# Causal mask of key blocks 1 and 3 moved from GpSimd into the transposed-score matmuls, with the block order and the buffer budget adjusted

A Trainium2 kernel in Tile, reviewed for correctness before it was run.

## The reference

~~~python
import numpy as np
import jax
import jax.numpy as jnp
def _softmax(x, axis=-1):
    return jax.nn.softmax(x, axis=axis)
def _gelu(x):
    return jax.nn.gelu(x, approximate=True)
def _silu(x):
    return jax.nn.silu(x)
def _sigmoid(x):
    return jax.nn.sigmoid(x)
def _layernorm(x, axis=-1, eps=1e-05):
    m = jnp.mean(x, axis=axis, keepdims=True)
    v = jnp.var(x, axis=axis, keepdims=True)
    return (x - m) / jnp.sqrt(v + eps)
def _scatter_add(tgt, idx, src, axis=0):
    return tgt.at[idx].add(src)
def _segment_sum(src, seg, n):
    return jax.ops.segment_sum(src, seg, n)
kernel_name = 'mk_macaron_d1_jaxref_r8_867f2d'
def setup_inputs(seed: int=0):
    np.random.seed(seed)
    _w = jnp.asarray
    def _L0_attn_setup():
        import jax, jax.numpy as jnp
        import numpy as np
        B, L, D = (2, 256, 128)
        H, HD = (16, 64)
        LD = 32
        key = jax.random.key(seed)
        ks = jax.random.split(key, 6)
        s = lambda fan_in: 1.0 / np.sqrt(fan_in)
        x_bld = jax.random.normal(ks[0], (B, L, D), dtype=jnp.float32)
        Wq = jax.random.normal(ks[1], (D, H, HD), dtype=jnp.float32) * s(D)
        Wkv_down = jax.random.normal(ks[2], (D, LD), dtype=jnp.float32) * s(D)
        Wk_up = jax.random.normal(ks[3], (LD, H, HD), dtype=jnp.float32) * s(LD)
        Wv_up = jax.random.normal(ks[4], (LD, H, HD), dtype=jnp.float32) * s(LD)
        Wout = jax.random.normal(ks[5], (H, HD, D), dtype=jnp.float32) * s(H * HD)
        return {'x_bld': x_bld, 'Wq': Wq, 'Wkv_down': Wkv_down, 'Wk_up': Wk_up, 'Wv_up': Wv_up, 'Wout': Wout}
    _L0_attn_in = _L0_attn_setup()
    def _L0_ffn_setup():
        import jax, jax.numpy as jnp
        import numpy as np
        INT4_QMAX = 7.0
        def simulate_quantize_int4(w):
            scale = jnp.max(jnp.abs(w)) / INT4_QMAX
            q = jnp.clip(jnp.round(w / scale), -8.0, 7.0)
            return q * scale
        key = jax.random.key(seed)
        k_x, k_w, k_bias, k_a, k_b = jax.random.split(key, 5)
        d_in, features, rank = (128, 128, 16)
        x = jax.random.normal(k_x, (4, 1024, d_in), dtype=jnp.float32)
        kernel = jax.random.normal(k_w, (d_in, features), dtype=jnp.float32)
        bias = jax.random.normal(k_bias, (features,), dtype=jnp.float32)
        a = jax.random.normal(k_a, (d_in, rank), dtype=jnp.float32) * (1.0 / np.sqrt(d_in))
        b = jax.random.normal(k_b, (rank, features), dtype=jnp.float32) * 0.01
        return {'x': x, 'kernel': kernel, 'bias': bias, 'a': a, 'b': b}
    _L0_ffn_in = _L0_ffn_setup()
    _d = {'L0_attn_x_bld': _L0_attn_in['x_bld'], 'L0_attn_Wq': _L0_attn_in['Wq'], 'L0_attn_Wkv_down': _L0_attn_in['Wkv_down'], 'L0_attn_Wk_up': _L0_attn_in['Wk_up'], 'L0_attn_Wv_up': _L0_attn_in['Wv_up'], 'L0_attn_Wout': _L0_attn_in['Wout'], 'L0_ffn_kernel': _L0_ffn_in['kernel'], 'L0_ffn_bias': _L0_ffn_in['bias'], 'L0_ffn_a': _L0_ffn_in['a'], 'L0_ffn_b': _L0_ffn_in['b']}
    _x0 = _d['L0_attn_x_bld']
    _d['L0_attn_x_bld'] = jax.random.normal(jax.random.fold_in(jax.random.key(seed), 1), (16, 512, 128), dtype=_x0.dtype)
    del _x0
    return _d
def reference(L0_attn_x_bld, L0_attn_Wq, L0_attn_Wkv_down, L0_attn_Wk_up, L0_attn_Wv_up, L0_attn_Wout, L0_ffn_kernel, L0_ffn_bias, L0_ffn_a, L0_ffn_b):
    def _L0_attn_ref(x_bld, Wq, Wkv_down, Wk_up, Wv_up, Wout):
        import jax, jax.numpy as jnp
        import numpy as np
        B, L, D = (2, 256, 128)
        H, HD = (16, 64)
        LD = 32
        q_blhd = jnp.einsum('bld,dhk->blhk', x_bld, Wq)
        latent_bll = jnp.einsum('bld,dc->blc', x_bld, Wkv_down)
        k_blhd = jnp.einsum('blc,chk->blhk', latent_bll, Wk_up)
        v_blhd = jnp.einsum('blc,chk->blhk', latent_bll, Wv_up)
        attn = jnp.einsum('bqhd,bkhd->bhqk', q_blhd, k_blhd) / jnp.sqrt(jnp.asarray(HD, dtype=x_bld.dtype))
        l = x_bld.shape[1]
        mask = (jnp.arange(l)[None, :] <= jnp.arange(l)[:, None])[None, None]
        neg_inf = jnp.finfo(attn.dtype).min
        attn = jax.nn.softmax(jnp.where(mask, attn, neg_inf), axis=-1)
        y_blhd = jnp.einsum('bhqk,bkhd->bqhd', attn, v_blhd)
        return jnp.einsum('bqhd,hdo->bqo', y_blhd, Wout)
    def _L0_ffn_ref(x, kernel, bias, a, b):
        import jax, jax.numpy as jnp
        import numpy as np
        INT4_QMAX = 7.0
        def simulate_quantize_int4(w):
            scale = jnp.max(jnp.abs(w)) / INT4_QMAX
            q = jnp.clip(jnp.round(w / scale), -8.0, 7.0)
            return q * scale
        w = simulate_quantize_int4(kernel)
        y = jnp.einsum('bsd,df->bsf', x, w) + bias
        lora = jnp.einsum('bsr,rf->bsf', jnp.einsum('bsd,dr->bsr', x, a), b)
        return y + lora
    x = L0_attn_x_bld
    x = x + 0.5 * _L0_ffn_ref(_layernorm(x, axis=-1), L0_ffn_kernel, L0_ffn_bias, L0_ffn_a, L0_ffn_b)
    x = x + _L0_attn_ref(_layernorm(x, axis=-1), L0_attn_Wq, L0_attn_Wkv_down, L0_attn_Wk_up, L0_attn_Wv_up, L0_attn_Wout)
    x = x + 0.5 * _L0_ffn_ref(_layernorm(x, axis=-1), L0_ffn_kernel, L0_ffn_bias, L0_ffn_a, L0_ffn_b)
    return x
_drawn_inputs = setup_inputs
def setup_inputs(seed=0):
    import zlib
    import numpy as np
    out = dict(_drawn_inputs(seed))
    spreads = {}
    factors = {'L0_ffn_a': 8.0, 'L0_ffn_b': 8.0}
    for name, (base, spread) in spreads.items():
        noise = np.random.default_rng([zlib.crc32(name.encode()), seed]).standard_normal(out[name].shape)
        drawn = base * np.exp(spread * noise) if base else spread * noise
        out[name] = jnp.asarray(drawn.astype(out[name].dtype))
    for name, factor in factors.items():
        out[name] = (out[name] * factor).astype(out[name].dtype)
    return out
~~~

## The kernel before

This version passed the check below.

~~~python
import math
from collections import deque
from contextlib import ExitStack
import concourse.bass as bass
import concourse.tile as tile
from concourse import bass_isa, mybir
from concourse.bass import ts
from concourse.masks import make_causal_mask, make_identity
from concourse._compat import with_exitstack
F32 = mybir.dt.float32
BF16 = mybir.dt.bfloat16
AF = mybir.ActivationFunctionType
ALU = mybir.AluOpType
AX = mybir.AxisListType
PSUM = bass.MemoryType.PSUM
P = 128
EPS = 1e-5
MASK = -1e30
ROUND = 12582912.0
@with_exitstack
def macaron_kernel(
    ctx: ExitStack,
    tc: tile.TileContext,
    x: bass.AP,
    wq_t: bass.AP,
    wkv: bass.AP,
    wk_t: bass.AP,
    wv_t: bass.AP,
    wout: bass.AP,
    ffn_w: bass.AP,
    ffn_bias: bass.AP,
    ffn_a_t: bass.AP,
    ffn_b: bass.AP,
    out: bass.AP,
):
    nc = tc.nc
    B, L, D = x.shape
    LD = wkv.shape[1]
    R = ffn_b.shape[0]
    HD = 64
    H = wq_t.shape[0] // HD
    NT = L // P
    NW = H * HD // P
    HG = P // LD
    NG = H // HG
    assert D == P and NT * P == L and L <= 512 and HG == 4 and H % HG == 0
    scale = HD**-0.5
    assert scale == 0.125
    const = ctx.enter_context(tc.tile_pool(name="const", bufs=1))
    small = ctx.enter_context(tc.tile_pool(name="small", bufs=6))
    io = ctx.enter_context(tc.tile_pool(name="io", bufs=3))
    act2 = ctx.enter_context(tc.tile_pool(name="act2", bufs=2))
    probs = ctx.enter_context(tc.tile_pool(name="probs", bufs=2))
    dram = ctx.enter_context(tc.tile_pool(name="dram", bufs=4, space=bass.MemoryType.DRAM))
    ps_t = ctx.enter_context(tc.tile_pool(name="ps_t", bufs=4, space=PSUM))
    ps_s = ctx.enter_context(tc.tile_pool(name="ps_s", bufs=2, space=PSUM))
    def bank(name):
        return ps_t.tile([P, 512], F32, tag="tx", name=name)
    def two_banks(name):
        return ps_s.tile([P, 2, 512], F32, tag="sx", name=name)
    between = deque()
    def take(name):
        return between.popleft()(name) if between else bank(name)
    ctx.enter_context(tc.manual_schedule())
    nc.scalar.preload_act_table_set("natural_log_exp_and_others")
    def load_x(b):
        x_sb = io.tile([P, NT, D], F32, tag="x", name=f"x_{b}")
        nc.sync.dma_start(x_sb, x[b].rearrange("(t p) d -> p t d", p=P))
        return x_sb
    def load_blocks(src, name):
        z = act2.tile([P, L // LD, LD], F32, tag=f"z_{name[0]}", name=f"z_{name}", bufs=2 if name[0] == "a" else 1)
        for j in range(HG):
            nc.sync.dma_start(
                z[ts(j, LD), :, :], src.rearrange("(n r) d -> r n d", r=LD)[:, :, ts(j, LD)]
            )
        return z
    xs, zs = {0: load_x(0)}, {0: None}
    w_sb = const.tile([P, D], F32, tag="w_sb", name="w_sb")
    nc.scalar.dma_start(w_sb, ffn_w)
    a_sb = const.tile([R, D], F32, tag="a_sb", name="a_sb")
    nc.scalar.dma_start(a_sb, ffn_a_t)
    b_sb = const.tile([R, D], F32, tag="b_sb", name="b_sb")
    nc.scalar.dma_start(b_sb, ffn_b)
    bias_sb = const.tile([P, D], F32, tag="bias_sb", name="bias_sb")
    nc.scalar.dma_start(bias_sb, ffn_bias.partition_broadcast(P))
    wkv_sb = const.tile([P, LD], F32, tag="wkv_sb", name="wkv_sb")
    nc.scalar.dma_start(wkv_sb, wkv)
    def load_heads(src, n, name):
        t = const.tile([P, NW, n], F32, tag=name, name=name)
        nc.sync.dma_start(t, src.rearrange("(t p) n -> p t n", p=P))
        return t
    wq_sb = load_heads(wq_t, D, "wq_sb")
    wk_sb = load_heads(wk_t, LD, "wk_sb")
    xs[1] = load_x(1)
    zs[1] = load_blocks(x[1], "a1")
    wv_sb = load_heads(wv_t, LD, "wv_sb")
    wo_sb = load_heads(wout, D, "wo_sb")
    ident = const.tile([P, P], F32, tag="ident", name="ident")
    make_identity(nc, ident)
    ones_f = const.tile([P, P], F32, tag="ones_f", name="ones_f")
    nc.vector.memset(ones_f, 1.0)
    terms = []
    for k in range(2):
        t3 = const.tile([P, NT, P], BF16, tag=f"terms{k}", name=f"terms{k}")
        nc.vector.memset(t3, 0.0)
        terms.append(t3)
    ones_u = const.tile([P, 2, P], BF16, tag="ones_u", name="ones_u")
    eps = const.tile([P, 1], F32, tag="eps", name="eps")
    nc.vector.memset(eps, EPS)
    centre = const.tile([P, P], F32, tag="centre", name="centre")
    nc.vector.tensor_scalar(centre, ident, -1.0 / D, None, ALU.add)
    ident_b = const.tile([P, P], BF16, tag="ident_b", name="ident_b")
    nc.vector.tensor_copy(ident_b, ident)
    eye_b = const.tile([P, LD], BF16, tag="eye_b", name="eye_b")
    for h in range(HG):
        rows = slice(h * LD, (h + 1) * LD)
        nc.vector.tensor_copy(eye_b[rows, :], ident[rows, ts(h, LD)])
    eye2_b = const.tile([P, 2, LD], BF16, tag="eye2_b", name="eye2_b")
    for k in range(2):
        nc.vector.tensor_copy(eye2_b[:, k, :], eye_b)
    for u in range(2):
        pick = const.tile([P, 1], F32, tag=f"pick{u}", name=f"pick{u}")
        nc.vector.tensor_reduce(pick, ident.rearrange("p (h c) -> p c h", c=LD)[:, 3 * u : 3 * u + 3, :], AX.XY, ALU.max)
        nc.vector.tensor_scalar(ones_u[:, u, :], ones_f, pick, None, ALU.mult)
    mask_w = const.tile([P, NT, P], BF16, tag="mask_w", name="mask_w")
    nc.gpsimd.memset(mask_w, 0.0)
    def masks():
        for h in range(HG):
            rows = slice(h * LD, (h + 1) * LD)
            nc.gpsimd.affine_select(
                mask_w[rows, :, :], mask_w[rows, :, :], pattern=[[-LD, NT], [1, P]],
                compare_op=ALU.is_ge, fill=MASK, base=0, channel_multiplier=-1,
            )
    def keep_clock(n):
        idle = bank("idle")
        for _ in range(n):
            nc.tensor.matmul(idle[:, :P], lhsT=ident, rhs=ident, start=True, stop=True)
    def split(v, n, name):
        c = const.tile([P, n], F32, tag=f"{name}_c", name=f"{name}_c")
        hi = const.tile([P, n], F32, tag=f"{name}_hi", name=f"{name}_hi")
        lo = const.tile([P, n], F32, tag=f"{name}_lo", name=f"{name}_lo")
        nc.vector.tensor_scalar(c, v, 4097.0, None, ALU.mult)
        nc.vector.tensor_tensor(hi, c, v, ALU.subtract)
        nc.vector.tensor_tensor(hi, c, hi, ALU.subtract)
        nc.vector.tensor_tensor(lo, v, hi, ALU.subtract)
        return hi, lo
    def divisor(den, name):
        rden = const.tile([P, 1], F32, tag=f"{name}_r", name=f"{name}_r")
        nc.vector.reciprocal(rden, den)
        nden = const.tile([P, 1], F32, tag=f"{name}_n", name=f"{name}_n")
        nc.vector.tensor_scalar(nden, den, -1.0, None, ALU.mult)
        return (rden, *split(nden, 1, f"{name}_sd"))
    def divide(num, den, n, name):
        rden, d_hi, d_lo = den
        q = const.tile([P, n], F32, tag=f"{name}_q", name=f"{name}_q")
        nc.vector.tensor_scalar(q, num, rden, None, ALU.mult)
        q_hi, q_lo = split(q, n, f"{name}_sq")
        rest = const.tile([P, n], F32, tag=f"{name}_e", name=f"{name}_e")
        nc.vector.scalar_tensor_tensor(rest, q_hi, d_hi, num, ALU.mult, ALU.add)
        nc.vector.scalar_tensor_tensor(rest, q_hi, d_lo, rest, ALU.mult, ALU.add)
        nc.vector.scalar_tensor_tensor(rest, q_lo, d_hi, rest, ALU.mult, ALU.add)
        nc.vector.scalar_tensor_tensor(rest, q_lo, d_lo, rest, ALU.mult, ALU.add)
        nc.vector.scalar_tensor_tensor(q, rest, rden, q, ALU.mult, ALU.add)
        return q
    seven = const.tile([P, 1], F32, tag="seven", name="seven")
    nc.vector.memset(seven, 7.0)
    seven = divisor(seven, "qs")
    w_eff = const.tile([P, D], F32, tag="w_eff", name="w_eff")
    def largest_of_rows():
        wmax = const.tile([P, 1], F32, tag="wmax", name="wmax")
        nc.vector.tensor_reduce(wmax, w_sb, AX.X, ALU.max, apply_absolute_value=True)
        return wmax
    def largest_weight(wmax):
        tp = take("wmax_t")
        nc.tensor.transpose(tp[:1, :P], wmax, ident)
        top = const.tile([1, 1], F32, tag="wtop", name="wtop")
        nc.vector.tensor_reduce(top, tp[:1, :P], AX.X, ALU.max)
        row = const.tile([1, P], F32, tag="wrow", name="wrow")
        nc.vector.tensor_scalar(row, ones_f[:1, :], top, None, ALU.mult)
        tp = take("wrow_t")
        nc.tensor.transpose(tp[:, :1], row, ident[:1, :1])
        wmax_all = const.tile([P, 1], F32, tag="wmax_all", name="wmax_all")
        nc.vector.tensor_copy(wmax_all, tp[:, :1])
        return wmax_all
    def quantised(qscale, ab):
        quant = divide(w_sb, divisor(qscale, "qw"), D, "qw")
        nc.vector.tensor_scalar(quant, quant, ROUND, -ROUND, ALU.add, ALU.add)
        nc.vector.tensor_scalar(quant, quant, 7.0, -8.0, ALU.min, ALU.max)
        nc.vector.tensor_scalar(quant, quant, qscale, None, ALU.mult)
        nc.vector.tensor_tensor(w_eff, ab[:, :D], quant, ALU.add)
        nc.vector.tensor_scalar(w_eff, w_eff, 0.5, None, ALU.mult)
    w_mid = const.tile([P, D], F32, tag="w_mid", name="w_mid")
    def centred():
        mid = take("w_mid_ps")
        nc.tensor.matmul(mid[:, :D], lhsT=centre, rhs=w_eff, start=True, stop=True)
        nc.vector.tensor_copy(w_mid, mid[:, :D])
    wqk = const.tile([P, NW, 2, LD], F32, tag="wqk", name="wqk")
    wqk_flat = wqk.rearrange("p t r c -> p (t r c)")
    wqk_raw = act2.tile([P, L], F32, tag="osb", name="wqk_raw", bufs=4)[:, : NW * 2 * LD].rearrange(
        "p (t r c) -> p t r c", r=2, c=LD)
    wqk_ps = two_banks("wqk_ps")
    def query_weights():
        for t in range(NW):
            for r in range(2):
                rows = slice(r * HD, (r + 1) * HD)
                nc.tensor.matmul(
                    wqk_ps[:, r, ts(t, LD)], lhsT=wq_sb[rows, t, :], rhs=wk_sb[rows, t, :],
                    start=True, stop=True,
                )
    def query_weights_out():
        for r in range(2):
            nc.scalar.activation(
                wqk_raw[:, :, r, :], wqk_ps[:, r, : NW * LD].rearrange("p (t c) -> p t c", c=LD), AF.Copy, scale=scale
            )
    def centred_query_weights():
        mid = bank("wqk_mid")
        product(mid, centre, wqk_raw.rearrange("p t r c -> p (t r c)"))
        nc.scalar.copy(wqk_flat, mid)
    wvo = const.tile([P, NG, D], F32, tag="wvo", name="wvo")
    def value_weights():
        for r in range(2):
            rows = slice(r * HD, (r + 1) * HD)
            acc = take(f"wvo_ps{r}")
            for g in range(NG):
                for j in range(r, HG, 2):
                    nc.tensor.matmul(
                        acc[ts(j, LD), ts(g, D)], lhsT=wv_sb[rows, (g * HG + j) // 2, :],
                        rhs=wo_sb[rows, (g * HG + j) // 2, :], start=True, stop=True,
                    )
            for j in range(r, HG, 2):
                nc.vector.tensor_copy(
                    wvo[ts(j, LD), :, :], acc[ts(j, LD), : NG * D].rearrange("p (g d) -> p g d", d=D)
                )
            yield
    wkv4 = const.tile([P, HG, LD], F32, tag="wkv4", name="wkv4")
    wkv4_flat = wkv4.rearrange("p j c -> p (j c)")
    def latent_weights():
        mid = bank("wkv_mid")[:, :LD]
        nc.tensor.matmul(mid, lhsT=centre, rhs=wkv_sb, start=True, stop=True)
        nc.scalar.copy(wkv4, mid.unsqueeze(1).to_broadcast([P, HG, LD]))
    bias_bc = bias_sb.unsqueeze(1).to_broadcast([P, NT, D])
    COLUMNS = {"c": 0, "b": NT, "a": 2 * NT}
    def ln_tile(name):
        return {
            "name": name,
            "stats": small.tile([P, 3 * NT, nc.vector.BN_STATS_DIM], F32, tag="stats", name=f"st_{name}", bufs=4),
            "mv": small.tile([P, 3 * NT, 2], F32, tag="mv", name=f"mv_{name}", bufs=4),
            "y": small.tile([P, 3 * NT], F32, tag="y", name=f"y_{name}", bufs=4),
            "e": small.tile([P, 3 * NT], F32, tag="e", name=f"e_{name}", bufs=4),
            "r": small.tile([P, 3 * NT], F32, tag="r", name=f"r_{name}", bufs=4),
        }
    def ln_stats(src, ln, what, blocks):
        c = COLUMNS[what]
        for t in blocks:
            nc.vector.bn_stats(ln["stats"][:, c + t, :], src[:, t, :])
        for t in blocks:
            nc.vector.bn_aggr(ln["mv"][:, c + t, :], ln["stats"][:, c + t, :])
    def columns(ln, whats):
        c = [COLUMNS[w] for w in whats]
        cols = slice(min(c), max(c) + NT)
        return [ln[k][:, cols] for k in ("y", "e", "r")] + [ln["mv"][:, cols, 1]]
    def ln_rstd(ln, whats):
        y, _, _, var = columns(ln, whats)
        nc.scalar.activation(y, var, AF.Ln, bias=eps)
        nc.scalar.activation(y, y, AF.Exp, scale=-0.5)
    def ln_newton(ln, whats):
        y, e, r, var = columns(ln, whats)
        nc.vector.scalar_tensor_tensor(e, var, EPS, y, ALU.add, ALU.mult)
        nc.vector.scalar_tensor_tensor(e, e, -0.5, y, ALU.mult, ALU.mult)
        nc.vector.scalar_tensor_tensor(r, e, 1.5, y, ALU.add, ALU.mult)
    def rstd(ln, what, t):
        return ln["r"][:, COLUMNS[what] + t : COLUMNS[what] + t + 1]
    def ln_scale(src, name, ln):
        xn = act2.tile([P, NT, D], F32, tag="xn", name=f"xn_{name}")
        for t in range(NT):
            nc.scalar.activation(xn[:, t, :], src[:, t, :], AF.Copy, scale=rstd(ln, "b", t))
        return xn
    def by_way_of_dram(src, name):
        there = dram.tile([L, D], F32, tag=f"blocks_{name[0]}", name=f"blocks_{name}", bufs=2)
        nc.sync.dma_start(there.rearrange("(t p) d -> p t d", p=P), src)
        return load_blocks(there, name)
    def turn_blocks(z, name, tag):
        xt = act2.tile([P, L], F32, tag=tag, name=f"{tag}_{name}")
        nc.vector.transpose(xt, z.rearrange("p n c -> p (n c)"))
        return xt
    def turn(src, name, tag):
        tp = take(f"tp_{name}")
        for t in range(NT):
            nc.tensor.transpose(tp[:, ts(t, P)], src[:, t, :], ident)
        xt = act2.tile([P, L], F32, tag=tag, name=f"{tag}_{name}")
        nc.scalar.copy(xt, tp[:, :L])
        return xt
    def with_bias(src, name, engine):
        xb = act2.tile([P, NT, D], F32, tag="xb", name=f"xb_{name}")
        engine.tensor_tensor(xb, src, bias_bc, ALU.add)
        return xb
    def product(dst, w, mv, start=True, stop=True):
        for h in range(HG):
            nc.tensor.matmul(
                dst[ts(h, LD), :], lhsT=w[:, ts(h, LD)], rhs=mv, start=start, stop=stop, skip_group_check=True
            )
    def ffn(xt, ln, xb, name, tag, bufs):
        fp = take(f"fp_{name}").rearrange("p (t d) -> p t d", d=D)
        for t in range(NT):
            product(fp[:, t, :], xt[:, ts(t, P)], w_mid)
        dst = io.tile([P, NT, D], F32, tag=tag, name=f"{tag}_{name}", bufs=bufs)
        for t in range(NT):
            nc.vector.scalar_tensor_tensor(
                dst[:, t, :], fp[:, t, :], rstd(ln, name[0], t), xb[:, t, :], ALU.mult, ALU.add
            )
        return dst
    lns = {}
    def ln_of(what, b):
        w = b + {"c": 2, "b": -1, "a": -2}[what]
        if w not in lns:
            lns[w] = ln_tile(f"w{w}")
        return lns[w]
    def normalised(w):
        whats = [k for k, b in (("c", w - 2), ("b", w + 1), ("a", w + 2)) if 0 <= b < (B - 2 if k == "c" else B)]
        ln_rstd(lns[w], whats)
        yield
        ln_newton(lns[w], whats)
        yield
    def front(b, st):
        x_sb, z = xs.pop(b), zs.pop(b)
        na, nb = f"a{b}", f"b{b}"
        la = ln_of("a", b) if b > 1 else st["first"]
        lb = ln_of("b", b) if b > 0 else st["first_b"]
        if b + 2 < B:
            xs[b + 2] = load_x(b + 2)
        if 0 < b < B - 1:
            zs[b + 1] = load_blocks(x[b + 1], f"a{b + 1}")
        ln_stats(x_sb, la, "a", (0, 1))
        yield
        ln_stats(x_sb, la, "a", (2, 3))
        yield
        xt = turn_blocks(z, na, "xt_a") if b else turn(x_sb, na, "xt_a")
        yield
        xb = with_bias(x_sb, na, nc.gpsimd if b > 1 else nc.vector)
        yield
        x1 = st["x1"] = ffn(xt, la, xb, na, "x1", 6)
        yield
        ln_stats(x1, lb, "b", (0, 1))
        yield
        ln_stats(x1, lb, "b", (2, 3))
        yield
        xn = ln_scale(x1, nb, lb)
        if b:
            z = by_way_of_dram(xn, nb)
        yield
        xnt = turn_blocks(z, nb, "xnt_b") if b else turn(xn, nb, "xnt_b")
        yield
        mp = take(f"kt_ps_{b}")
        product(mp[:, :L], wkv4_flat, xnt)
        kt = st["kt"] = act2.tile([P, L], F32, tag="kt", name=f"kt_{b}", bufs=3)
        nc.vector.tensor_copy(kt, mp[:, :L])
        def query(g):
            mp = take(f"qt_ps_{b}_{g}")
            product(mp, wqk_flat[:, ts(g, P)], xnt)
            if g % 2 == 0:
                st["qt", g] = act2.tile([P, 2, L], F32, tag="qt", name=f"qt_{b}_{g}", bufs=4)
            nc.scalar.copy(st["qt", g - g % 2][:, g % 2, :], mp)
        query(0)
        yield
        query(1)
        yield
        mp = take(f"lat_ps_{b}")[:, : NT * LD].rearrange("p (t c) -> p t c", c=LD)
        for t in range(NT):
            nc.tensor.transpose(mp[:, t, :], kt[:LD, ts(t, P)], ident[:LD, :LD])
        lat = st["lat"] = act2.tile([P, NT, LD], F32, tag="lat", name=f"lat_{b}", bufs=3)
        nc.vector.tensor_copy(lat, mp)
        yield
        query(2)
        yield
        query(3)
        yield
    FRONT_STEPS = (-19.5, -18.5, -14.5, -15, -14.25, -13.5, -12.5, -5, -3, -2.25, -1, 0.75, 3, 4)
    TAIL_STEPS = (1.75, 2.5, 2.75, 3.5, 4, 6, 6.75)
    NORMALISED_STEPS = (4, 4.5)
    def tail(b, st, late=False):
        x2 = io.tile([P, NT, D], F32, tag="x2", name=f"x2_{b}")
        nm = f"c{b}"
        ln = ln_tile(nm) if late else ln_of("c", b)
        for half in (0, 1):
            yp = take(f"yp_{b}_{half}")[:, : 2 * D]
            for t in (0, 1):
                for g in range(NG):
                    product(yp[:, ts(t, D)], st["ot"][:, g, ts(2 * half + t, P)], wvo[:, g, :],
                            t == 0 and g == 0, g == NG - 1)
            nc.vector.tensor_tensor(
                x2[:, ts(half, 2), :], yp.rearrange("p (t d) -> p t d", d=D), st["x1"][:, ts(half, 2), :], ALU.add
            )
            if half and not late:
                z = by_way_of_dram(x2, nm)
            yield
            ln_stats(x2, ln, "c", (2 * half, 2 * half + 1))
            yield
        if late:
            xt = turn(x2, nm, "xt_c")
            yield
            ln_rstd(ln, "c")
            yield
            ln_newton(ln, "c")
        xb = with_bias(x2, nm, nc.gpsimd)
        yield
        if not late:
            xt = turn_blocks(z, nm, "xt_c")
            yield
        x3 = ffn(xt, ln, xb, nm, "x3", 3)
        nc.sync.dma_start(out[b].rearrange("(t p) d -> p t d", p=P), x3)
        yield
    STEP = ((0, 0), (1, 0), (2, 0), (1, 1), (0, 1))
    T_BLOCKS = (((0, 0, 512, 0),), ((3, 384, 128, 0), (1, 128, 384, P)))
    def s_parts(sc, st, g, kind, u, pair):
        small_, large = [], []
        diag = (sc[:, :, 384:].unsqueeze(2), sc[:, :, 256:].rearrange("p k (d n) -> p k d n", d=2),
                sc.rearrange("p k (u n) -> p k u n", u=2)[:, :, :, P:])[kind]
        for s in range(NT):
            for k in range(2):
                rows = ts(2 * pair + k, LD)
                small_.append((diag[:, k, :, ts(s, LD)], mask_w[rows, s, :],
                               eye2_b[rows, : diag.shape[2], :], s == 0, False))
        for i, v, col in (((3, u, 0),), ((2, u, 0), (0, u, 384)), ((1, 0, 0), (1, 1, 256)))[kind]:
            n = (i + 1) * P
            for k in range(2):
                rows = ts(2 * pair + k, LD)
                large.append((sc[:, k, col : col + n], st["qt", g][rows, v, ts(i, P)], st["kt"][rows, :n],
                              False, True))
        return small_, large
    def t_parts(sc, st, g, kind, u, pair):
        small_, large = [], []
        for k in range(2):
            h = 2 * pair + k
            rows = ts(h, LD)
            tx = sc[k]
            if kind < 2:
                for n_, (j, q0, n, col) in enumerate(T_BLOCKS[kind]):
                    small_.append((tx[:, col : col + n], ones_u[h * LD : h * LD + 6, u, :],
                                   st["rows", g][h * LD : h * LD + 6, q0 : q0 + n], False, True))
                    large.append((tx[:, col : col + n], st["kt"][rows, ts(j, P)],
                                  st["qt", g][rows, u, q0 : q0 + n], n_ == 0, False))
            else:
                both = tx.rearrange("p (b u n) -> p u b n", b=2, u=2)
                for v in range(2):
                    small_.append((both[:, v], ones_u[h * LD : h * LD + 6, v, :],
                                   st["rows", g][h * LD : h * LD + 6, 256:].rearrange("p (b n) -> p b n", b=2),
                                   False, True))
                large.append((both, st["kt"][rows, ts(2, P)],
                              st["qt", g][rows, :, 256:].rearrange("p u (b n) -> p u b n", b=2), True, False))
        half = len(small_) // 2
        small_ = [x for two in zip(small_[:half], small_[half:]) for x in two]
        half = len(large) // 2
        return [x for two in zip(large[:half], large[half:]) for x in two], small_
    def probabilities(st, g, kind):
        if ("pt", kind, g) not in st:
            st["pt", kind, g] = probs.tile(
                [P, 4, HG, P], F32, tag=f"pt{kind}", name=f"pt{kind}_{st['b']}_{g}", bufs=1 if kind == 2 else 2
            )
        return st["pt", kind, g]
    def merge(*streams):
        at = [0.0] * len(streams)
        streams = [deque(seq) for seq in streams]
        while any(streams):
            k = min((k for k in range(len(streams)) if streams[k]), key=lambda k: at[k])
            for _ in range(2):
                dst, w, mv, first, last = streams[k].popleft()
                nc.tensor.matmul(dst, lhsT=w, rhs=mv, start=first, stop=last, skip_group_check=True)
            at[k] += math.prod(mv.shape[1:]) * (1 if mv.dtype == BF16 else 4)
    def find_maxima(sx, st, g, kind, u, pair):
        if ("nmax", g) not in st:
            st["nmax", g] = small.tile([P, NT, HG, 2], F32, tag="nmax", name=f"nmax_{st['b']}_{g}")
        nmax = st["nmax", g]
        heads = ts(pair, 2)
        if kind < 2:
            for i, col in (((3, 0),), ((2, 0), (0, 384)))[kind]:
                nc.vector.tensor_reduce(
                    nmax[:, i, heads, u], sx[:, :, col : col + (i + 1) * P], AX.X, ALU.max, negate=True
                )
        else:
            nc.vector.tensor_reduce(
                nmax[:, 1, heads, :], sx.rearrange("p k (u n) -> p k u n", u=2), AX.X, ALU.max, negate=True
            )
    def exponentials(tx, st, g, kind, u, pair):
        pt = probabilities(st, g + (u if kind < 2 else 0), kind)
        if isinstance(tx, list):
            for k in range(2):
                nc.scalar.activation(
                    pt[:, :, 2 * pair + k, :], tx[k].rearrange("p (b n) -> p b n", n=P), AF.Exp
                )
        else:
            nc.scalar.activation(
                pt[:, :, ts(pair, 2), :].rearrange("p b k n -> p k b n"),
                tx.rearrange("p k (b n) -> p k b n", n=P), AF.Exp,
            )
    def zeros(st, g, kind, u, heads=slice(0, 4)):
        pt = st["pt", kind, g + (u if kind < 2 else 0)]
        diag = pt[:, : (1 if kind == 0 else 2), heads].rearrange("p b k n -> p (b k) n")
        nc.gpsimd.affine_select(
            diag, diag, pattern=[[0, diag.shape[1]], [1, P]], compare_op=ALU.is_ge,
            fill=0.0, base=0, channel_multiplier=-1,
        )
    def burst(n, s_at, t_at):
        s_kind, t_kind = STEP[n % 5], STEP[(n - LAG) % 5]
        ss, tt, s_seq, t_seq = [], [], [], []
        for k in range(2):
            if t_at:
                tt.append([bank(f"tx_{t_at[0]['b']}_{t_at[1]}_{n}") for _ in range(2)])
                t_seq.append(sum(t_parts(tt[k], *t_at, *t_kind, k), []))
            ss.append(two_banks(f"sx_{s_at[0]['b']}_{s_at[1]}_{n}"))
            s_seq.append(sum(s_parts(ss[k], *s_at, *s_kind, 1 - k), []))
        if t_at:
            merge(t_seq[0] + s_seq[1], s_seq[0] + t_seq[1])
        else:
            merge(s_seq[0])
            merge(s_seq[1])
        for k in range(2):
            find_maxima(ss[k], *s_at, *s_kind, 1 - k)
            if t_at:
                exponentials(tt[k], *t_at, *t_kind, k)
        if n % STEPS == STEPS - 1:
            maxima(*s_at)
        if t_at:
            zeros(*t_at, *t_kind)
    def late_burst(t_at, i, apart=True):
        t_kind = STEP[i]
        name = f"tx_late{i}"
        tt = [[bank(name), bank(name)] if apart else two_banks(name), two_banks(name)]
        merge(*(sum(t_parts([tt[k][:, j, :] for j in range(2)] if k or not apart else tt[k], *t_at, *t_kind, k), [])
                for k in range(2)))
        for k in range(2):
            exponentials(tt[k], *t_at, *t_kind, k)
            if i == 4:
                zeros(*t_at, *t_kind, ts(k, 2))
        if i < 4:
            zeros(*t_at, *t_kind)
    def maxima(st, g):
        t3 = terms[g // 2 % 2].rearrange("p i (h c) -> p (i h) c", c=LD)
        left = st["nmax", g].rearrange("p i h u -> p (i h) u")
        term = [t3[:, :, r : r + 4 : 3] for r in range(3)]
        rests = [small.tile([P, NT * HG, 2], F32, tag=f"rest{r}", name=f"rest{r}_{st['b']}_{g}") for r in range(2)]
        nc.gpsimd.tensor_copy(term[0], left)
        nc.gpsimd.tensor_tensor(rests[0], left, term[0], ALU.subtract)
        nc.gpsimd.tensor_copy(term[1], rests[0])
        nc.gpsimd.tensor_tensor(rests[1], rests[0], term[1], ALU.subtract)
        nc.gpsimd.tensor_copy(term[2], rests[1])
    def maxima_t(st, g):
        tp = take(f"mt_{st['b']}_{g}")
        for i in range(NT):
            product(tp[:, ts(i, P)], terms[g // 2 % 2][:, i, :], ident_b)
        rows = st["rows", g] = act2.tile([P, L], BF16, tag="rows", name=f"rows_{st['b']}_{g}", bufs=2)
        nc.scalar.copy(rows, tp)
    def add_01(st, g, k):
        if k == 0:
            st["b01", g] = probs.tile([P, 3, HG, P], F32, tag="b01", name=f"b01_{st['b']}_{g}")
        flat = [t.rearrange("p b k n -> p (b k n)")[:, ts(k, 6 * P)] for t in (
            st["b01", g], st["pt", 0, g][:, 1:], st["pt", 1, g][:, 1:])]
        nc.gpsimd.tensor_tensor(*flat, ALU.add)
    def add_2(st, g, u):
        b01 = st["b01", g + u][:, 1]
        nc.gpsimd.tensor_tensor(b01, b01, st["pt", 2, g][:, u], ALU.add)
    def add_23(st, g, u):
        both = st["b23", g + u] = probs.tile([P, HG, P], F32, tag="b23", name=f"b23_{st['b']}_{g + u}")
        nc.gpsimd.tensor_tensor(both, st["pt", 2, g][:, 2 + u], st["pt", 1, g + u][:, 0], ALU.add)
    def blocks(dst, w, tile_, start=False):
        for h in range(HG):
            mv = tile_[:, :, h, :]
            nc.tensor.matmul(
                dst[ts(h, LD), :].rearrange("p (b n) -> p b n", n=P), lhsT=w[h] if isinstance(w, list) else w,
                rhs=mv, start=start, stop=True, skip_group_check=True,
            )
    def of_group(st, g, u):
        return st["pt", 2, g].rearrange("p (b u) k n -> p u b k n", u=2)[:, u]
    def values(st, g, u, o_ps=None):
        keep, o_ps = o_ps is not None, o_ps or take(f"o_{st['b']}_{g + u}")
        p0, p1, lat = st["pt", 0, g + u], st["pt", 1, g + u], st["lat"]
        blocks(o_ps, lat[:, 0, :], p0, start=True)
        blocks(o_ps[:, P:], lat[:, 1, :], p1[:, 1:])
        blocks(o_ps[:, 256:], lat[:, 2, :], of_group(st, g, u))
        blocks(o_ps[:, 384:], lat[:, 3, :], p1[:, :1])
        if not keep:
            st["osb", g + u] = act2.tile([P, L], F32, tag="osb", name=f"osb_{st['b']}_{g + u}", bufs=4)
            nc.scalar.copy(st["osb", g + u], o_ps)
    def sum_products(st, g, u, s_ps):
        g1, w = g + u, ones_f[:, :LD]
        blocks(s_ps[:, :P], w, st["pt", 0, g1][:, :1], start=True)
        blocks(s_ps[:, P:], w, st["b01", g1])
        blocks(s_ps[:, 384:], w, st["b23", g1].unsqueeze(1))
    def sums(st, g, u):
        b, g1 = st["b"], g + u
        s_ps = take(f"s_{b}_{g1}")
        sum_products(st, g, u, s_ps)
        ssb = act2.tile([P, L], F32, tag="ssb", name=f"ssb_{b}_{g1}", bufs=3)
        nc.scalar.copy(ssb, s_ps)
        sums_d = dram.tile([HG, L], F32, tag="sums", name=f"sums_{b}_{g1}")
        for h in range(HG):
            nc.sync.dma_start(sums_d[h : h + 1], ssb[h * LD : h * LD + 1, :])
        st["sums", g1] = small.tile([P, HG * L // P], F32, tag="sum", name=f"sum_{b}_{g1}")
        nc.sync.dma_start(st["sums", g1], sums_d.rearrange("h n -> (h n)").rearrange("(p n) -> p n", p=P))
    def late_outputs(st, g, u, half, bank, keys_0):
        p0, p1 = st["pt", 0, g + u], st["pt", 1, g + u]
        if keys_0:
            parts = [(p0[:, 2 * half : 2 * half + 2], 0, 0)]
        elif half == 0:
            parts = [(p1[:, 1:2], 1, P)]
        else:
            parts = [(p1[:, 2:], 1, 0), (of_group(st, g, u), 2, 0), (p1[:, :1], 3, P)]
        for col in (256, 0):
            for n_, (tile_, j, q) in enumerate(parts):
                blocks(bank[:, col + q : col + q + P * tile_.shape[1]], ones_f[:, :LD] if col else st["lat"][:, j, :],
                       tile_, start=not keys_0 and col > 0 and n_ == 0)
    def divided(dst, out_, sums_):
        rec = act2.tile([P, L], F32, tag="ssb", name="late", bufs=3)[:, : dst.shape[1]]
        nc.vector.reciprocal(rec, sums_)
        nc.vector.tensor_tensor(dst, out_, rec, ALU.mult)
    def turned(st):
        if "ot" not in st:
            st["ot"] = act2.tile([P, NG, L], F32, tag="ot", name=f"ot_{st['b']}")
        return st["ot"]
    def reciprocals(st, g):
        rec = small.tile([P, HG * L // P], F32, tag="rec", name=f"rec_{st['b']}_{g}")
        nc.vector.reciprocal(rec, st["sums", g])
        recs = dram.tile([HG, L], F32, tag="recs", name=f"recs_{st['b']}_{g}")
        nc.sync.dma_start(recs.rearrange("h n -> (h n)").rearrange("(p n) -> p n", p=P), rec)
        rb = st["rb", g] = act2.tile([P, L], F32, tag="rb", name=f"rb_{st['b']}_{g}", bufs=3)
        for h in range(HG):
            nc.sync.dma_start(rb[ts(h, LD), :], recs[h : h + 1, :].partition_broadcast(LD))
    def normalise(st, g):
        nc.gpsimd.tensor_tensor(turned(st)[:, g, :], st["osb", g], st["rb", g], ALU.mult)
    def last_tail(st, yp):
        b = st["b"]
        x2 = io.tile([P, NT, D], F32, tag="x2", name=f"x2_{b}")
        ln = ln_tile(f"c{b}")
        tps = [bank(f"tp_c{b}") for _ in range(2)]
        xt = act2.tile([P, NT, P], F32, tag="xt_c", name=f"xt_c_c{b}")
        fp = bank(f"fp_c{b}").rearrange("p (t d) -> p t d", d=D)
        for u in range(2):
            nc.vector.tensor_tensor(
                x2[:, ts(u, 2), :], yp[u][:, : 2 * D].rearrange("p (t d) -> p t d", d=D), st["x1"][:, ts(u, 2), :], ALU.add
            )
            for t in (2 * u, 2 * u + 1):
                nc.tensor.transpose(tps[u][:, ts(t % 2, P)], x2[:, t, :], ident)
            nc.scalar.copy(xt[:, ts(u, 2), :], tps[u][:, : 2 * P].rearrange("p (t n) -> p t n", n=P))
        ln_stats(x2, ln, "c", range(NT))
        ln_rstd(ln, "c")
        xb = act2.tile([P, NT, D], F32, tag="xb", name=f"xb_c{b}")
        nc.vector.tensor_tensor(xb, x2, bias_bc, ALU.add)
        ln_newton(ln, "c")
        x3 = io.tile([P, NT, D], F32, tag="x3", name=f"x3_c{b}")
        for t in range(NT):
            nc.tensor.matmul(fp[:, t, :], lhsT=xt[:, t, :], rhs=w_mid, start=True, stop=True)
        for u in range(2):
            for t in (2 * u, 2 * u + 1):
                nc.vector.scalar_tensor_tensor(
                    x3[:, t, :], fp[:, t, :], rstd(ln, "c", t), xb[:, t, :], ALU.mult, ALU.add
                )
            queue = nc.scalar if u else nc.sync
            queue.dma_start(out[b].rearrange("(t p) d -> p t d", p=P)[:, ts(u, 2), :], x3[:, ts(u, 2), :])
    states = [{"b": b} for b in range(B)]
    groups = [(states[b], g) for b in range(B) for g in range(0, NG, 2)]
    N = len(groups)
    STEPS = len(STEP)
    LAG = STEPS + 1
    states[0]["first"], states[0]["first_b"], states[1]["first"] = (ln_tile(k) for k in ("a0", "b0", "a1"))
    first, second = front(0, states[0]), front(1, states[1])
    masks()
    wmax = largest_of_rows()
    next(first)
    next(first)
    ln_rstd(states[0]["first"], "a")
    keep_clock(6)
    wmax_all = largest_weight(wmax)
    qscale = divide(wmax_all, seven, 1, "qs")
    next(first)
    query_weights()
    query_weights_out()
    latent_weights()
    centred_query_weights()
    nc.vector.tensor_scalar(bias_sb, bias_sb, 0.5, None, ALU.mult)
    ab = take("ab")
    nc.tensor.matmul(ab[:, :D], lhsT=a_sb, rhs=b_sb, start=True, stop=True)
    quantised(qscale, ab)
    keep_clock(4)
    centred()
    ln_newton(states[0]["first"], "a")
    next(first)
    next(first)
    next(first)
    next(first)
    ln_rstd(states[0]["first_b"], "b")
    next(second)
    next(second)
    ln_newton(states[0]["first_b"], "b")
    ln_rstd(states[1]["first"], "a")
    keep_clock(14)
    next(first)
    next(second)
    next(second)
    next(first)
    next(first)
    ln_newton(states[1]["first"], "a")
    next(second)
    def at(n, lag=0):
        slot = (n - lag) // STEPS
        return groups[slot] if 0 <= slot < N else None
    WINDOW = NG // 2 * STEPS
    todo = {}
    def plan(gen, base, steps):
        for x in steps:
            todo.setdefault(base + x, []).append(gen)
    def parts(when):
        gens = todo.pop(when, ())
        for gen in gens:
            next(gen)
        return bool(gens)
    plan(first, 0, (0, 0.75, 3, 4))
    plan(second, 0, (0.5, 1.5))
    plan(second, WINDOW, FRONT_STEPS[7:])
    for w in range(B):
        plan(normalised(w), w * WINDOW, NORMALISED_STEPS)
    for b in range(2, B):
        plan(front(b, states[b]), b * WINDOW, FRONT_STEPS)
    for b in range(B - 2):
        plan(tail(b, states[b]), (b + 2) * WINDOW, TAIL_STEPS)
    late_tail = tail(B - 2, states[B - 2], True)
    plan(value_weights(), 0, (12, 13))
    def due(n, k, lag=LAG):
        at_ = at(n, lag + k)
        return at_ if at_ and (n - lag - k) % STEPS == 0 else None
    def turn_maxima(n):
        if due(n, STEPS, 0):
            maxima_t(*due(n, STEPS, 0))
    def ready_work(n):
        for u in range(2):
            if due(n, 2 + 3 * u):
                st, g = due(n, 2 + 3 * u)
                add_01(st, g + u, 0)
                add_01(st, g + u, 1)
            if due(n, 3 + 2 * u):
                add_2(*due(n, 3 + 2 * u), u)
            if due(n, 3 + u):
                add_23(*due(n, 3 + u), u)
    for n in range(N * STEPS):
        parts(n - 0.5)
        ready_work(n)
        burst(n, at(n), at(n, LAG))
        for u in range(2):
            if due(n, 8 + 2 * u):
                st, g = due(n, 8 + 2 * u)
                normalise(st, g + u)
        if n >= LAG:
            between.extend((bank, bank, lambda name: two_banks(name)[:, 0, :]))
        parts(n - 0.25)
        for u in range(2):
            if due(n, 3 + 2 * u):
                values(*due(n, 3 + 2 * u), u)
            if due(n, 4 + 2 * u):
                sums(*due(n, 4 + 2 * u), u)
        turn_maxima(n)
        if not parts(n) and n < LAG:
            keep_clock(4)
        for u in range(2):
            if due(n, 6 + 2 * u):
                st, g = due(n, 6 + 2 * u)
                reciprocals(st, g + u)
        between.clear()
    assert not todo
    (st, g), (_, gp), (st_p, g_p) = groups[N - 1], groups[N - 2], groups[N - 3]
    n = N * STEPS
    ready_work(n)
    late_burst((st, gp), 4)
    turn_maxima(n)
    sums(st, gp, 0)
    ready_work(n + 1)
    late_burst((st, g), 0)
    normalise(st_p, g_p + 1)
    values(st, gp, 1)
    late_burst((st, g), 1)
    sums(st, gp, 1)
    next(late_tail)
    ready_work(n + 3)
    late_burst((st, g), 2)
    reciprocals(st, gp)
    next(late_tail)
    next(late_tail)
    ready_work(n + 4)
    late_burst((st, g), 3)
    reciprocals(st, gp + 1)
    next(late_tail)
    o_ps, s_ps = bank("o_late"), bank("s_late")
    values(st, g, 0, o_ps)
    sum_products(st, g, 0, s_ps)
    normalise(st, gp)
    divided(turned(st)[:, g, :], o_ps, s_ps)
    late_burst((st, g), 4, False)
    halves = [bank("o_last"), bank("o_last")]
    for half in (0, 1):
        late_outputs(st, g, 1, half, halves[half], False)
    normalise(st, gp + 1)
    yp = [bank("yp_last"), bank("yp_last")]
    def project(g_, blocks_):
        for t in blocks_:
            product(yp[t // 2][:, ts(t % 2, P)], st["ot"][:, g_, ts(t, P)], wvo[:, g_, :],
                    g_ == 0 and t % 2 == 0, g_ == NG - 1)
    project(0, range(NT))
    for half in (0, 1):
        late_outputs(st, g, 1, half, halves[half], True)
    between.extend(2 * (lambda name: two_banks(name)[:, 0, :],))
    next(late_tail)
    next(late_tail)
    next(late_tail)
    project(1, range(NT))
    project(2, range(NT))
    for half in (0, 1):
        divided(turned(st)[:, g + 1, ts(half, 256)], halves[half][:, :256], halves[half][:, 256:])
    next(late_tail)
    for half in (0, 1):
        project(3, (2 * half, 2 * half + 1))
    last_tail(st, yp)
def kernel(
    L0_attn_x_bld, L0_attn_Wq, L0_attn_Wkv_down, L0_attn_Wk_up, L0_attn_Wv_up, L0_attn_Wout,
    L0_ffn_kernel, L0_ffn_bias, L0_ffn_a, L0_ffn_b,
):
    import numpy as np
    import concourse.bacc as bacc
    from concourse.bass_utils import run_bass_kernel_spmd
    def heads_first(w):
        w = np.asarray(w)
        return w.reshape(w.shape[0], -1).T
    wout = np.asarray(L0_attn_Wout)
    bias = np.asarray(L0_ffn_bias)
    ins = {
        "x": L0_attn_x_bld,
        "wq_t": heads_first(L0_attn_Wq),
        "wkv": L0_attn_Wkv_down,
        "wk_t": heads_first(L0_attn_Wk_up),
        "wv_t": heads_first(L0_attn_Wv_up),
        "wout": wout.reshape(-1, wout.shape[2]),
        "ffn_w": L0_ffn_kernel,
        "ffn_bias": bias.reshape(1, -1),
        "ffn_a_t": np.asarray(L0_ffn_a).T,
        "ffn_b": L0_ffn_b,
    }
    nc = bacc.Bacc("TRN2", target_bir_lowering=False, num_devices=1)
    arrays, args = {}, []
    for name, a in ins.items():
        a = np.ascontiguousarray(a)
        arrays[f"in_{name}_dram"] = a
        args.append(
            nc.dram_tensor(f"in_{name}_dram", a.shape, mybir.dt.from_np(a.dtype), kind="ExternalInput").ap()
        )
    shape = arrays["in_x_dram"].shape
    args.append(nc.dram_tensor("out_0_dram", shape, F32, kind="ExternalOutput").ap())
    with tile.TileContext(nc) as tc:
        macaron_kernel(tc, *args)
    r = run_bass_kernel_spmd(nc, [arrays], core_ids=[0])
    return r.results[0]["out_0_dram"]
~~~

## The change

The change takes the causal zeroing of the kind-1 probability tiles off GpSimd. The 26 spare rows per head of the bf16 `terms` operand now hold a repeating one-hot of the query index. A new stationary `mask_t` pairs them with MASK for every future key, so the matmul that subtracts the row maxima also adds the mask, in five query pieces. Kind-1 columns are reordered so that key block 1 comes first and key block 3 last, every consumer follows, and `xn` drops to one buffer to pay for the new constants.

~~~diff
--- before.py
+++ after.py
@@ -129,8 +129,36 @@
             rows = slice(h * LD, (h + 1) * LD)
             nc.gpsimd.affine_select(
                 mask_w[rows, :, :], mask_w[rows, :, :], pattern=[[-LD, NT], [1, P]],
                 compare_op=ALU.is_ge, fill=MASK, base=0, channel_multiplier=-1,
+            )
+    PIECE = LD - 6
+    PIECES = [(s, min(PIECE, P - s * PIECE)) for s in range(-(-P // PIECE))]
+    mask_t = const.tile([P, 2, len(PIECES), P], BF16, tag="mask_t", name="mask_t")
+    every = const.tile([P, PIECE], BF16, tag="every", name="every")
+    def masks_t():
+        nc.gpsimd.tensor_copy(every, ident[:, :PIECE])
+        for s, n in PIECES[1:]:
+            nc.gpsimd.tensor_tensor(every[:, :n], every[:, :n], ident_b[:, s * PIECE : s * PIECE + n], ALU.max)
+        for t3 in terms:
+            nc.gpsimd.tensor_copy(
+                t3.rearrange("p i (h c) -> p (i h) c", c=LD)[:, :, 6:],
+                every.unsqueeze(1).to_broadcast([P, NT * HG, PIECE]),
+            )
+        nc.gpsimd.memset(mask_t[:, 0], 0.0)
+        for h in range(HG):
+            rows = mask_t[h * LD : (h + 1) * LD, 0]
+            nc.gpsimd.affine_select(
+                rows, rows, pattern=[[PIECE, len(PIECES)], [-1, P]],
+                compare_op=ALU.is_ge, fill=MASK, base=-6, channel_multiplier=1,
+            )
+            nc.gpsimd.affine_select(
+                rows, rows, pattern=[[0, len(PIECES)], [0, P]],
+                compare_op=ALU.is_ge, fill=0.0, base=-6, channel_multiplier=1,
+            )
+        for u in (1, 0):
+            nc.gpsimd.tensor_tensor(
+                mask_t[:, u], mask_t[:, 0], ones_u[:, u, :].unsqueeze(1).to_broadcast([P, len(PIECES), P]), ALU.add
             )
     def keep_clock(n):
         idle = bank("idle")
         for _ in range(n):
@@ -270,9 +298,9 @@
         nc.vector.scalar_tensor_tensor(r, e, 1.5, y, ALU.add, ALU.mult)
     def rstd(ln, what, t):
         return ln["r"][:, COLUMNS[what] + t : COLUMNS[what] + t + 1]
     def ln_scale(src, name, ln):
-        xn = act2.tile([P, NT, D], F32, tag="xn", name=f"xn_{name}")
+        xn = act2.tile([P, NT, D], F32, tag="xn", name=f"xn_{name}", bufs=1)
         for t in range(NT):
             nc.scalar.activation(xn[:, t, :], src[:, t, :], AF.Copy, scale=rstd(ln, "b", t))
         return xn
     def by_way_of_dram(src, name):
@@ -409,9 +437,9 @@
         x3 = ffn(xt, ln, xb, nm, "x3", 3)
         nc.sync.dma_start(out[b].rearrange("(t p) d -> p t d", p=P), x3)
         yield
     STEP = ((0, 0), (1, 0), (2, 0), (1, 1), (0, 1))
-    T_BLOCKS = (((0, 0, 512, 0),), ((3, 384, 128, 0), (1, 128, 384, P)))
+    T_BLOCKS = (((0, 0, 512, 0),), ((1, 128, 384, 0), (3, 384, 128, 384)))
     def s_parts(sc, st, g, kind, u, pair):
         small_, large = [], []
         diag = (sc[:, :, 384:].unsqueeze(2), sc[:, :, 256:].rearrange("p k (d n) -> p k d n", d=2),
                 sc.rearrange("p k (u n) -> p k u n", u=2)[:, :, :, P:])[kind]
@@ -433,11 +461,18 @@
             h = 2 * pair + k
             rows = ts(h, LD)
             tx = sc[k]
             if kind < 2:
+                out_, of = tx.rearrange("p (b n) -> p b n", n=P), st["rows", g].rearrange("p (b n) -> p b n", n=P)
+                if kind == 1:
+                    for s, n in PIECES:
+                        q = slice(s * PIECE, s * PIECE + n)
+                        small_.append((out_[:, 0:4:3, q], mask_t[rows, u, s, :], of[rows, 1:4:2, q], False, True))
+                    small_.append((out_[:, 1:3], ones_u[h * LD : h * LD + 6, u, :],
+                                   of[h * LD : h * LD + 6, 2:], False, True))
+                else:
+                    small_.append((out_, ones_u[h * LD : h * LD + 6, u, :], of[h * LD : h * LD + 6], False, True))
                 for n_, (j, q0, n, col) in enumerate(T_BLOCKS[kind]):
-                    small_.append((tx[:, col : col + n], ones_u[h * LD : h * LD + 6, u, :],
-                                   st["rows", g][h * LD : h * LD + 6, q0 : q0 + n], False, True))
                     large.append((tx[:, col : col + n], st["kt"][rows, ts(j, P)],
                                   st["qt", g][rows, u, q0 : q0 + n], n_ == 0, False))
             else:
                 both = tx.rearrange("p (b u n) -> p u b n", b=2, u=2)
@@ -492,8 +527,10 @@
                 pt[:, :, ts(pair, 2), :].rearrange("p b k n -> p k b n"),
                 tx.rearrange("p k (b n) -> p k b n", n=P), AF.Exp,
             )
     def zeros(st, g, kind, u, heads=slice(0, 4)):
+        if kind == 1:
+            return
         pt = st["pt", kind, g + (u if kind < 2 else 0)]
         diag = pt[:, : (1 if kind == 0 else 2), heads].rearrange("p b k n -> p (b k) n")
         nc.gpsimd.affine_select(
             diag, diag, pattern=[[0, diag.shape[1]], [1, P]], compare_op=ALU.is_ge,
@@ -552,16 +589,16 @@
     def add_01(st, g, k):
         if k == 0:
             st["b01", g] = probs.tile([P, 3, HG, P], F32, tag="b01", name=f"b01_{st['b']}_{g}")
         flat = [t.rearrange("p b k n -> p (b k n)")[:, ts(k, 6 * P)] for t in (
-            st["b01", g], st["pt", 0, g][:, 1:], st["pt", 1, g][:, 1:])]
+            st["b01", g], st["pt", 0, g][:, 1:], st["pt", 1, g][:, :3])]
         nc.gpsimd.tensor_tensor(*flat, ALU.add)
     def add_2(st, g, u):
         b01 = st["b01", g + u][:, 1]
         nc.gpsimd.tensor_tensor(b01, b01, st["pt", 2, g][:, u], ALU.add)
     def add_23(st, g, u):
         both = st["b23", g + u] = probs.tile([P, HG, P], F32, tag="b23", name=f"b23_{st['b']}_{g + u}")
-        nc.gpsimd.tensor_tensor(both, st["pt", 2, g][:, 2 + u], st["pt", 1, g + u][:, 0], ALU.add)
+        nc.gpsimd.tensor_tensor(both, st["pt", 2, g][:, 2 + u], st["pt", 1, g + u][:, 3], ALU.add)
     def blocks(dst, w, tile_, start=False):
         for h in range(HG):
             mv = tile_[:, :, h, :]
             nc.tensor.matmul(
@@ -573,11 +610,11 @@
     def values(st, g, u, o_ps=None):
         keep, o_ps = o_ps is not None, o_ps or take(f"o_{st['b']}_{g + u}")
         p0, p1, lat = st["pt", 0, g + u], st["pt", 1, g + u], st["lat"]
         blocks(o_ps, lat[:, 0, :], p0, start=True)
-        blocks(o_ps[:, P:], lat[:, 1, :], p1[:, 1:])
+        blocks(o_ps[:, P:], lat[:, 1, :], p1[:, :3])
         blocks(o_ps[:, 256:], lat[:, 2, :], of_group(st, g, u))
-        blocks(o_ps[:, 384:], lat[:, 3, :], p1[:, :1])
+        blocks(o_ps[:, 384:], lat[:, 3, :], p1[:, 3:])
         if not keep:
             st["osb", g + u] = act2.tile([P, L], F32, tag="osb", name=f"osb_{st['b']}_{g + u}", bufs=4)
             nc.scalar.copy(st["osb", g + u], o_ps)
     def sum_products(st, g, u, s_ps):
@@ -600,11 +637,11 @@
         p0, p1 = st["pt", 0, g + u], st["pt", 1, g + u]
         if keys_0:
             parts = [(p0[:, 2 * half : 2 * half + 2], 0, 0)]
         elif half == 0:
-            parts = [(p1[:, 1:2], 1, P)]
+            parts = [(p1[:, :1], 1, P)]
         else:
-            parts = [(p1[:, 2:], 1, 0), (of_group(st, g, u), 2, 0), (p1[:, :1], 3, P)]
+            parts = [(p1[:, 1:3], 1, 0), (of_group(st, g, u), 2, 0), (p1[:, 3:], 3, P)]
         for col in (256, 0):
             for n_, (tile_, j, q) in enumerate(parts):
                 blocks(bank[:, col + q : col + q + P * tile_.shape[1]], ones_f[:, :LD] if col else st["lat"][:, j, :],
                        tile_, start=not keys_0 and col > 0 and n_ == 0)
@@ -662,8 +699,9 @@
     LAG = STEPS + 1
     states[0]["first"], states[0]["first_b"], states[1]["first"] = (ln_tile(k) for k in ("a0", "b0", "a1"))
     first, second = front(0, states[0]), front(1, states[1])
     masks()
+    masks_t()
     wmax = largest_of_rows()
     next(first)
     next(first)
     ln_rstd(states[0]["first"], "a")
~~~

## The check

The check is the build for the chip, then a run in the instruction-level simulator with its race detector on. The run must end, and the outputs must be finite and agree with the reference within bounds. The ways it can end:

A. it passes
B. a data race: two accesses to the same memory (SBUF, PSUM or DRAM) that nothing orders, a PSUM bank conflict among them
C. a semaphore race: a wait that different increments can meet, or an increment or clear that is not ordered with a wait and can change what the wait sees
D. deadlock or hang: instructions wait on each other for ever, whether the build finds the cycle, the simulator stops, or the run times out
E. NaN or inf turns up in an output or on the way
F. wrong values: finite, but they differ from the reference by more than the check allows
G. a read of memory that was never written or still holds another tile's data, or an access out of bounds
H. the build refuses the kernel: no space, an operand or instruction that the hardware rules do not allow, or a check of the builder such as low-precision accumulation
I. the chip stops the program with an error

## The review, before the run

**Mask algebra: safe.** `PIECE` is 26, and `PIECES` covers 26, 26, 26, 26 and 24 queries. `every[q, j]` is 1 where q mod 26 = j. After `maxima_t`, row 6+j of each head therefore carries that one-hot.
- The first `affine_select` keeps 0 where 26s + (c−6) − key >= 0 and fills MASK elsewhere, which is the causal rule.
- The second clears rows 0 to 5.
- Adding `ones_u` in the order `(1, 0)` reads the bare plane 0 before overwriting it.
- A zero one-hot times −1e30 is a finite zero, and Exp of about −1e30 is 0. No NaN or inf arises.

**Layout: safe.** Kind-1 blocks are now (key block, query block) = (1,1), (1,2), (1,3), (3,3).
- The diagonals are 0 and 3, which match `out_[:, 0:4:3, q]` against `of[rows, 1:4:2, q]`.
- The unmasked pair is `out_[:, 1:3]` against `of[..., 2:]`.
- `add_01` uses `[:, :3]`, `add_23` uses `[:, 3]`, `values` uses `:3` and `3:`, and `late_outputs` uses `:1`, `1:3` and `3:`. All agree.
- `zeros` skips only kind 1. Kinds 0 and 2 keep theirs.

**PSUM: safe.** Each head has its own bank and row group. The 384-column matmul starts the bank, the 128-column one overwrites columns whose bits are clear, and the small ones then accumulate. Kind 1 has 4 large and 12 small matmuls per pair. The count is even, so `merge` can pop two at a time.

**Ordering: safe.** `masks_t` reads `ident_b` and `ones_u` and writes into the zeroed `terms`, all issued earlier on VectorE. Its writes touch columns 6 to 31, while `maxima` writes columns 0 to 5. Dropping the GpSimd pass leaves Exp followed by the adds and matmuls, which are tracked tile dependencies.

**`xn` with one slot: safe.** `xn_b0` is consumed by `turn` before `xn_b1` is written around step 5. Later trips are ten steps apart, and the store to DRAM is issued in the same segment as the write. No wait cycle appears.

**SBUF space: the doubtful place.** Bytes per partition, each slot rounded up to 32:

| Pool | Content | Bytes |
|---|---|---|
| const | before 27392; `mask_t` 2·5·128·2 = 2560; `every` 52 → 64 | 30016 |
| small | stats 1152, mv 384, y/e/r 768, nmax 768, rests 1536, sum and rec 768 | 5376 |
| io | x 6144, x1 12288, x2 6144, x3 6144 | 30720 |
| act2 | z 8192, osb 8192, xn 2048, xt/xnt 12288, xb 4096, kt 6144, qt 16384, lat 1536, rows 2048, ssb 6144, rb 6144, ot 16384 | 89600 |
| probs | pt0 and pt1 32768, pt2 8192, b01 12288, b23 4096 | 57344 |

The total is 213056. The Trainium skill's "SBUF — State Buffer" page gives 224 KiB active less 16 KiB of DMA-descriptor scratch, which is 208 KiB or 212992 bytes. The new version is 64 bytes over, and any further reserved constants make it worse.

The earlier version totals 212480 and fits. The change adds 2624 bytes and recovers only 2048 from `xn`, a net growth of 576.

Without the rounding the sum would be about 212236 and would fit. The 22 four-byte constants such as `eps`, `pick0` and `qs_r`, together with the 48-byte y/e/r slots, decide it. The least trustworthy line is `mask_t = const.tile([P, 2, len(PIECES), P], BF16, ...)`, together with `every` and the partial refund `bufs=1` on `xn`.

**Operand rules: safe.** The 32-row bf16 operands start at multiples of 32. Strided slices of the same style already exist (`r : r + 4 : 3`). GpSimd touches only SBUF.

Chances: A 35%, B 1%, C 1%, D 2%, E 1%, F 3%, G 1%, H 55%, I 1%.

Forecast: H

## The result

The version was refused by the build.

~~~text
AssertionError: tensor_tensor on nc.gpsimd: max with in0 dt.bfloat16, in1 dt.bfloat16 and out dt.bfloat16 has no Pool-engine datapath: with a floating-point out the Pool engine runs only pow, or add, subtract and mult on floating-point inputs (neuron-cc: NCC_IBIR766 "the Pool engine only supports pow/add/subtract/mult for float TensorTensor", or NCC_IXCG966 / NCC_IXCG083 when in0 is a 32- or 64-bit integer); use nc.vector.tensor_tensor
  line 892, in kernel: macaron_kernel(tc, *args)
  line 703, in macaron_kernel: masks_t()
  line 141, in masks_t: nc.gpsimd.tensor_tensor(every[:, :n], every[:, :n], ident_b[:, s * PIECE : s * PIECE + n], ALU.max)
~~~

## The repair

A later version passed the same check. Against the failing version:

~~~diff
--- before.py
+++ after.py
@@ -64,7 +64,7 @@
     ctx.enter_context(tc.manual_schedule())
     nc.scalar.preload_act_table_set("natural_log_exp_and_others")
     def load_x(b):
-        x_sb = io.tile([P, NT, D], F32, tag="x", name=f"x_{b}")
+        x_sb = io.tile([P, NT, D], F32, tag="x", name=f"x_{b}", bufs=2)
         nc.sync.dma_start(x_sb, x[b].rearrange("(t p) d -> p t d", p=P))
         return x_sb
     def load_blocks(src, name):
@@ -138,7 +138,7 @@
     def masks_t():
         nc.gpsimd.tensor_copy(every, ident[:, :PIECE])
         for s, n in PIECES[1:]:
-            nc.gpsimd.tensor_tensor(every[:, :n], every[:, :n], ident_b[:, s * PIECE : s * PIECE + n], ALU.max)
+            nc.gpsimd.tensor_tensor(every[:, :n], every[:, :n], ident_b[:, s * PIECE : s * PIECE + n], ALU.add)
         for t3 in terms:
             nc.gpsimd.tensor_copy(
                 t3.rearrange("p i (h c) -> p (i h) c", c=LD)[:, :, 6:],
@@ -354,9 +354,8 @@
         na, nb = f"a{b}", f"b{b}"
         la = ln_of("a", b) if b > 1 else st["first"]
         lb = ln_of("b", b) if b > 0 else st["first_b"]
-        if b + 2 < B:
-            xs[b + 2] = load_x(b + 2)
         if 0 < b < B - 1:
+            xs[b + 1] = load_x(b + 1)
             zs[b + 1] = load_blocks(x[b + 1], f"a{b + 1}")
         ln_stats(x_sb, la, "a", (0, 1))
         yield
~~~

## Which parts matter

Each of these was run through the same check:

- only the part of the repair at lines 67 to 67 (from `x_sb = io.tile([P, NT, D], F32, tag="x", name=f"x_{b}")`) of the failing version: was refused by the build, as before
- only the part of the repair at lines 141 to 141 (from `nc.gpsimd.tensor_tensor(every[:, :n], every[:, :n], ident_b[:, s * PIE`) of the failing version: was refused by the build ("ValueError: Not enough space for pool "probs" with 56 kb per partition, max_allocated=0 in MemoryType.SB. There was 55.78125 kb per partition left /   Pool allocated at kernel.py:53 /   line 892, in kernel: macaron_kernel(tc, *args)")
- only the part of the repair at lines 357 to 360 (from `if b + 2 < B:`) of the failing version: was refused by the build, as before
- the repair without its part at lines 67 to 67 (from `x_sb = io.tile([P, NT, D], F32, tag="x", name=f"x_{b}")`) of the failing version: was refused by the build ("ValueError: Not enough space for pool "probs" with 56 kb per partition, max_allocated=0 in MemoryType.SB. There was 55.78125 kb per partition left /   Pool allocated at kernel.py:53 /   line 891, in kernel: macaron_kernel(tc, *args)")
- the repair without its part at lines 141 to 141 (from `nc.gpsimd.tensor_tensor(every[:, :n], every[:, :n], ident_b[:, s * PIE`) of the failing version: was refused by the build, as before
- the repair without its part at lines 357 to 360 (from `if b + 2 < B:`) of the failing version: deadlocked ("DeadlockException: Deadlock detected! / Tile x_5_1153 (needed by I-1154, InstDMACopy from kernel.py::68) is waiting for a slot of tag 'x' of pool 'io' (bufs=2); all of that tag's slots are held by x_3_381, x_4_511. / Tile sx_1_2_16_1654 (needed by I-1660, InstMatmult from kernel.py::502) is waiting for a slot of tag 'sx' of pool 'ps_s' (bufs=2); all of that tag's slots are held by sx_1_2_15_1550, sx_1_2_15_1553.")

## Why

**The fault.** `masks_t()` builds the repeating one-hot with `nc.gpsimd.tensor_tensor(every[:, :n], every[:, :n], ident_b[:, s * PIECE : s * PIECE + n], ALU.max)`. Both inputs and the output are bf16. The builder allows a float `tensor_tensor` on the Pool engine only for pow, add, subtract and mult, so it raises at the first such call it traces. The cause is the pairing of engine, operation and floating-point dtype. Shapes and addresses do not enter into it.

**Cure of the first refusal.** The repair writes `ALU.add`. The one-hots that are combined never overlap. Element [q, j] is 1 only for the piece s with q = 26·s + j, so at most one piece contributes to any element, and the sum of 0s and 1s equals their maximum exactly. This is a real cure with the same values. The message also offers `nc.vector.tensor_tensor`; that was not run.

**A second fault lay behind it.** With line 141 alone repaired, the build stops at "Not enough space for pool "probs" with 56 kb per partition", with 55.78125 kb left. That is 57344 bytes wanted against 57120, so 224 are missing. `mask_t` (2·5·128·2 = 2560 bytes) and `every` (52 bytes) are new, and `bufs=1` on `xn` gives back only one tile of 4·128·4 = 2048 bytes. The `max` refusal hid this because it comes while `masks_t()` is being traced.

The line `bufs=2` on `x` frees one more tile of 2048 bytes, which covers the 224. The repair without that line meets the same space refusal.

**The third part follows from the second.** With two `x` slots and the old load two batches ahead, the build deadlocks. With NG = 4, `STEPS` is 5, `LAG` is 6 and `WINDOW` is 10. Counted from the code:

- The `x_5` load is in the first segment of `front(3)`, planned at 10.5. It is a DMA on `nc.sync`.
- The last reader of holder `x_3` is `with_bias`, the fourth segment of `front(3)`. In sorted order it falls at 15.5, on `nc.gpsimd`. In code order the waiter therefore precedes the holder's last read.
- Between the two, `normalise` at n = 14 runs on GpSimd and reads `rb`, which `reciprocals` at n = 12 fills through `nc.sync`, behind the `x_5` load.

So `x_5` waits for `x_3`, its last reader stands behind `normalise`, and `normalise` waits for a DMA behind `x_5`. The `sx` line of the message fits this. `reciprocals` at n = 14 puts VectorE behind a sums DMA issued at n = 12, so `find_maxima` of burst 15 does not free its tiles for burst 16. This chain assumes that each queue keeps code order under `manual_schedule()`. The message itself names only the waiters and holders.

Moving the load to `xs[b + 1] = load_x(b + 1)` means `front(3)` loads `x_4` when `x_2` has already had its last read, at 5.5. Two slots then suffice.

**What the runs decide.** Line 141 alone decides the reported error. Lines 67 and 357 do not touch it: each alone is refused as before. All three are needed to pass. The mask algebra, the block reordering and the single `xn` slot stay unchanged in the passing version.

**Not settled.** The runs give the byte count of `probs` and the space left for it, but not the counts of the other pools. They also do not test the smaller saving that 224 bytes would need.

## On a chip

No program exists to harm a chip, because the build refuses it. The tool message cites a neuron-cc rule (NCC_IBIR766) that refuses float `max` on the Pool engine, so it presents the limit as one of the engine; what the silicon would do with it is not shown.

## The review in hindsight

The letter was right, but for the second refusal and not the first. The review forecast H over SBUF space, and the run with only line 141 repaired confirms that shortage. The step that found it was setting `mask_t` and `every` against the single `xn` tile given back. Its figure of 64 bytes over was short of the 224 that the message implies.

It missed the reported fault at "**Operand rules: safe.** The 32-row bf16 operands start at multiples of 32 ... GpSimd touches only SBUF." That checked partitions and memory space, and took the operation itself for granted on that engine. No page of the Trainium skill lists the float `tensor_tensor` operations that the Pool engine runs, but the earlier passing version gave a warning. Every `tensor_tensor` that it sends to GpSimd uses `ALU.add`, `ALU.subtract` or `ALU.mult`, while `ALU.max` appears only on `nc.vector`. The new `max` on `nc.gpsimd` was the one `tensor_tensor` operation there without a precedent.

## What to carry to other kernels

When a change gives an engine new work, check each operation together with its dtype against what that engine supports; float `tensor_tensor` on GpSimd is limited to pow, add, subtract and mult. An operation that the passing code never used on that engine deserves the first look. A build refusal can hide another, so count SBUF bytes per pool as well. When a slot is taken away to make room, also move any prefetch that relied on it: here two slots with a load two batches ahead deadlocked.
